# A change to a kernel

A Trainium2 kernel in Tile. Each change is traced through the code before it is run; then its result is given, and at the end why.

## The inputs

From the reference program:

~~~python
kernel_name = 'mk_macaron_d2_jaxref_r8_47e290'
~~~

The reference program's inputs, by name, type and shape:

~~~text
L0_attn_x: float32 [2, 1024, 128]
L0_attn_W_qkv: float32 [384, 128]
L0_attn_b_qkv: float32 [384]
L0_ffn_Win: float32 [128, 64]
L0_ffn_bin_: float32 [64]
L0_ffn_W1: float32 [64, 16]
L0_ffn_b1: float32 [64, 16]
L0_ffn_W2: float32 [64, 16]
L0_ffn_b2: float32 [64]
L0_ffn_Wout: float32 [64, 128]
L0_ffn_bout: float32 [128]
L1_attn_Wi_f: float32 [772, 128]
L1_attn_conv_w_f: float32 [512, 1, 4]
L1_attn_conv_b_f: float32 [512]
L1_attn_dt_bias_f: float32 [4]
L1_attn_A_log_f: float32 [4]
L1_attn_D_f: float32 [4]
L1_attn_norm_w_f: float32 [256]
L1_attn_Wo_f: float32 [128, 256]
L1_attn_Wi_b: float32 [772, 128]
L1_attn_conv_w_b: float32 [512, 1, 4]
L1_attn_conv_b_b: float32 [512]
L1_attn_dt_bias_b: float32 [4]
L1_attn_A_log_b: float32 [4]
L1_attn_D_b: float32 [4]
L1_attn_norm_w_b: float32 [256]
L1_attn_Wo_b: float32 [128, 256]
L1_ffn_gate_w: float32 [8, 128]
L1_ffn_w1: float32 [8, 128, 448]
L1_ffn_w2: float32 [8, 448, 128]
L1_ffn_w3: float32 [8, 128, 448]
~~~

## The kernel

This version passes the check below. Parts that the changes do not touch are left out, as marked.

~~~python
import math
from contextlib import ExitStack
from functools import partial
from itertools import chain
import numpy as np
import concourse.bass as bass
import concourse.tile as tile
from concourse import mybir
F32 = mybir.dt.float32
F32R = mybir.dt.float32r
I32 = mybir.dt.int32
AF = mybir.ActivationFunctionType
ALU = mybir.AluOpType
AX = mybir.AxisListType
PSUM = bass.MemoryType.PSUM
DRAM = bass.MemoryType.DRAM
B, T, D = 2, 1024, 128
NB = T // 128
E, CAP = 8, 320
NSLOT = E * CAP
FBS = (128, 128, 128, 64)
YB = 107
HOT = (6, 7)
WARM = 0
LOP = "PP"
KSE = "VAPP"
CHAIN = 3
NACT = 6
JORD = (4, 0, 5, 1, 6, 2, 7, 3)
EPS = 1e-5
SCALE = 1.0 / math.sqrt(8.0)
BOUND = 40.0
LG = "11"
RD = "11"
YF = "00"
YA = "00"
HP = "00"
AHEAD, CVP, LB, LC, SIDE0, SIDE = 1, 1, 1, 2, 4, 1
BUFS = dict(**{"as": 2}, raw=2, yg=3, rd=3, L=2, cth=1, xdt=2, xde=2, zs=2, ym=3, H=2, yT=2, xb=2, Gm=2, avs=1, o=2, mxq=1, sh=1, shh=1, shl=1)
SLOTS = (dict(xT="0", xn="1", cc="237"), dict(xT="4", xn="5", cc="689", r="68", sg="9", P="012374"))
E0 = dict(M="012345")
G1 = dict(A="6", B="7")
E1 = dict(M=("234567", "234567", "23567"))
L0 = dict(C="0", Q="1", T="1", R="2", Z="2", Y="3")
L1 = dict(C="4", Q="5", T="5", R="6", Z="6", Y="7")
H0 = dict(A="1")
H1 = dict(A="5")
P1 = dict(A="7")
F0 = dict(M="0123456")
F1 = dict(M=("01234567", "01234567", "01234567", "012345"), O="67")
def _bc(ap, shape):
    return ap.broadcast_to(shape)
class Net:
    def __init__(self, ctx, tc, I, out, stages=6):
        self.tc, self.nc, self.I, self.out, self.stages = tc, tc.nc, I, out, stages
        ec = ctx.enter_context
        pool = lambda st, name, **k: st.enter_context(tc.tile_pool(name=name, bufs=1, reuse_waits="tile", **k))
        self.cst = ec(tc.tile_pool(name="cst", bufs=1))
        self.sm = ec(tc.tile_pool(name="sm", bufs=2))
        self.dr = ec(tc.tile_pool(name="dr", bufs=1, space=DRAM))
        self.wp = pool(ctx, "wp")
        k4 = pool(ctx, "k4")
        A = ExitStack()
        self.big = pool(A, "att")
        with ExitStack() as S:
            self.ps, self.k4 = pool(S, "psA", space=PSUM), pool(S, "k4A")
            self.phase((dict(t="0123456789abc"),) * 2, False, A="012", B="34567")
            self.setup()
            self.run(self.ffn0(0, weights=self.ffnw))
            if stages > 1:
                self.attw()
                self.run(self.qkv(0))
            else:
                self.run(self.ffn0(1))
        self.k4 = k4
        if stages > 1:
            self.md = self.big2 = pool(A, "att2")
            with ExitStack() as S:
                self.ps = pool(S, "psB", space=PSUM)
                self.phase((dict(t="0123456"),) * 2, True, A="0", B="0")
                self.prep(0, 0)
                self.guard(0)
                self.attn(0, chain(self.clear(), self.ffn0(1), self.qkv(1)))
                self.prep(1, 0)
                self.guard(1)
                self.attn(1, self.early())
        A.close()
        P = ExitStack()
        self.ps = pool(P, "psC", space=PSUM)
        self.phase(SLOTS, False)
        self.big, self.mw, self.md = pool(ctx, "rest"), pool(ctx, "mw"), pool(ctx, "mdB")
        if stages > 3:
            self.moew()
        self.lnact = True
        pre = self.moe_pre if stages > 3 else None
        if stages > 2:
            self.go(1, G1, self.ffn0(1, pre))
        if stages > 3:
            self.go(0, E0, self.moe(0))
        if stages > 4:
            self.mambaw()
            self.go(1, E1, self.moe(1))
            self.banks[2:] = L0, L1
            self.go(0, H0, self.prelude(0))
            self.banks[1] = H1
            post = (lambda b, hot: [self.moe_pre(b, h, hot, True) for h in range(2)]) if stages > 5 else lambda b, hot: []
            self.mamba(0, [self.prelude(1)])
            self.banks[0] = H0
            self.mamba(1, post(0, ()))
            if stages > 5:
                self.go(1, P1, chain(*post(1, HOT)))
        elif stages > 3:
            self.go(0, {}, self.gather(0))
            self.go(1, E1, chain(self.moe(1), self.gather(1)))
        for b, f in enumerate((F0, F1)):
            if stages > 5:
                self.go(b, f, self.moe(b, HOT if b else ()))
                if b == 0:
                    self.go(b, f, self.gather(b))
            self.go(b, f, self.store(b))
        P.close()
    def go(self, b, banks, gen):
        self.banks[b] = banks
        for _ in gen:
            pass
    def store(self, b):
        for i in range(NB):
            self.nc.sync.dma_start(self.out[b, i * 128 : (i + 1) * 128, :], self.x[b][:, i, :])
            yield 0.2
    def early(self):
        if self.stages > 2:
            yield from self.ffn0(0, self.moe_pre if self.stages > 3 else None)
    def phase(self, slots, shadow, **banks):
        self.slots, self.shadow, self.banks, self.turn = slots, shadow, [banks, banks, {}, {}], {}
        self.wide = slots is SLOTS
        self.lnact = False
    @staticmethod
    def run(gen):
        for _ in gen:
            pass
    def pt(self, b, role, shape, name):
        q = self.banks[b].get(role) or self.banks[b]["M"]
        if not isinstance(q, str):
            q = q[min(self.step // 2, len(q) - 1)]
        k = self.turn[q] = self.turn.get(q, -1) + 1
        return self.ps.tile(shape, F32, name=name, tag="p" + q[k % len(q)], bufs=1)
    def t4(self, b, shape, name, role="t", dt=F32):
        q = self.slots[b].get(role) or self.slots[b]["t"]
        k = self.turn["s" + q] = self.turn.get("s" + q, -1) + 1
        c = q[k % len(q)]
        return (self.md if c in "789" and self.wide else self.k4).tile(shape, dt, name=name, tag="s" + c, bufs=1)
    def t1(self, b, shape, name, tag, dt=F32):
        return self.md.tile(shape, dt, name=name, tag=f"{tag}{b}", bufs=BUFS[tag])
    def ts(self, shape, name, b=0, dt=F32):
        n = math.prod(shape[1:])
        tag, bufs = ("ts1", 8) if n == 1 else ("ts16", 10) if n <= 16 else ("ts", 12)
        return self.sm.tile(shape, dt, name=name, tag=f"{tag}{b}", bufs=bufs)
    def ctile(self, name, shape, dt=F32):
        return self.cst.tile(shape, dt, name=name, tag=name)
    def cload(self, name, q=None, pool=None):
        ap = self.I[name]
        t = (pool or self.cst).tile(list(ap.shape), F32, name="c_" + name, tag="c_" + name)
        (q or self.nc.sync).dma_start(t, ap)
        return t
    def setup(self):
        nc, I = self.nc, self.I
        self.x, self.rt, self.lnout, self.lnh, self.ms, self.xc, self.cnt, self.sc, self.hot = [], {}, {}, {}, {}, {}, {}, {}, {}
        for b in range(B):
            self.x.append(self.ctile(f"x{b}", [128, NB, D]))
        self.loadx(0)
        self.fpk = self.wp.tile([128, 4, D], F32, name="fpk", tag="W2")
# ... lines 172 to 195 left out
        self.Xd = [self.dr.tile([NSLOT, D], F32, name=f"Xd{b}", tag=f"Xd{b}") for b in range(B)]
        self.vwd = self.dr.tile([len(HOT) * 2 * NB, 128], F32, name="vwd", tag="vwd")
        self.Yd = [self.dr.tile([NSLOT, D], F32, name=f"Yd{b}", tag=f"Yd{b}") for b in range(B)]
        self.gate = self.cload("gate", nc.scalar)
    def loadx(self, b):
        for h in range(2):
            rows = self.I["x"][b, h * 512 : (h + 1) * 512].rearrange("(i p) d -> p i d", p=128)
            self.nc.sync.dma_start(self.x[b][:, h * 4 : h * 4 + 4, :], rows)
    def warm(self):
        nc = self.nc
        z = self.t4(0, [128, 512], "z", dt=mybir.dt.bfloat16)
        nc.vector.memset(z, 0.0)
        for _ in range(WARM):
            nc.tensor.matmul(self.pt(0, "B", [128, 512], "pw"), z[:, 0:128], z, start=True, stop=True)
    def ffnw(self):
# ... lines 211 to 215 left out
        self.V = self.wp.tile([128, 8, D], F32, name="V", tag="W4")
# ... lines 217 to 231 left out
    def clear(self):
        nc = self.nc
        zz = self.t4(0, [128, 1024], "zz")
        nc.gpsimd.memset(zz, 0.0)
        for b in range(B):
            v = self.Xd[b].rearrange("(p r) d -> p (r d)", p=128)
            for s in range(0, 2560, 512):
                nc.sync.dma_start(v[:, s : s + 512], zz[:, 0:512])
            yield 1.0
    def mambaw(self):
        nc, I = self.nc, self.I
        self.wz = self.wp.tile([128, 512], F32, name="wz", tag="W2")
        nc.sync.dma_start(self.wz, I["wz"])
        nc.gpsimd.tensor_scalar(self.wz, self.wz, 0.5, 0.0, ALU.mult, ALU.add)
        self.wx = self.wp.tile([128, 2, 4, 128], F32, name="wx", tag="W4")
# ... lines 247 to 257 left out
        hb = self.mw.tile([128, 2, 8], F32, name="hb", tag="hb")
        nc.sync.dma_start(hb, I["headp"].partition_broadcast(128))
        self.dtb = hb[:, 0, :]
        self.Abc = self.mw.tile([128, 8], F32, name="Abc", tag="Abc")
# ... lines 262 to 264 left out
        self.Dg = self.mw.tile([128, 4, 128], F32, name="Dg", tag="Dg")
        for j in range(4):
            nc.gpsimd.tensor_scalar(self.Dg[:, j, :], self.ident, dc[:, j : j + 1], 0.0, ALU.mult, ALU.add)
        kr = self.mw.tile([128, 256], F32R, name="kr", tag="kr")
        kc = self.t1(1, [128, 256], "kc", "xdt")
        nc.sync.dma_start(kc, I["kmask"])
        nc.vector.tensor_copy(kr, kc)
        self.Kr = (kr[:, 0:128], kr[:, 128:256])
    def ln(self, b, h, half=False):
        nc = self.nc
        x = self.x[b]
        if self.lnh.get(b) is None:
            small = lambda name, w, n: self.sm.tile([128, NB] + w, F32, name=name, tag=f"{name}{b}", bufs=n)
            self.lnh[b] = small("st", [6], 2), small("mv", [2], 2), small("ve", [], 2), small("rs", [], 2), small("nm", [], 2)
            xT = None if half else self.t4(b, [128, T], "xT", "xT")
            self.lnout[b] = self.t4(b, [128, NB, D], "xn", "xn"), xT
            st, mv, ve, rs, nm = self.lnh[b]
        else:
            st, mv, ve, rs, nm = self.lnh[b]
            self.lnh[b] = None
        xn, xT = self.lnout[b]
        q = slice(h * 4, h * 4 + 4)
        for i in range(h * 4, h * 4 + 4):
            nc.vector.bn_stats(st[:, i, :], x[:, i, :])
            nc.vector.bn_aggr(mv[:, i, :], st[:, i, :])
        nc.vector.tensor_scalar(ve[:, q], mv[:, q, 1], EPS, None, ALU.add)
        nc.gpsimd.tensor_tensor(rs[:, q], ve[:, q], self.nhalf[:, q], ALU.pow)
        nc.vector.scalar_tensor_tensor(nm[:, q], mv[:, q, 0], -1.0, rs[:, q], ALU.mult, ALU.mult)
        for i in range(h * 4, h * 4 + 4):
            if not self.shadow and (i % 2 or self.lnact):
                nc.scalar.activation(xn[:, i, :], x[:, i, :], AF.Identity, bias=nm[:, i : i + 1], scale=rs[:, i : i + 1])
            else:
                nc.vector.tensor_scalar(xn[:, i, :], x[:, i, :], rs[:, i : i + 1], nm[:, i : i + 1], ALU.mult, ALU.add)
        yield 2.0
        pt = self.pt(b, "A", [128, 512], "pt")
        for i in range(4):
            nc.tensor.transpose(pt[:, i * 128 : (i + 1) * 128], xn[:, h * 4 + i, :], self.ident)
        if half:
            xT = self.lnout[b, h] = self.t1(b, [128, 512], "xTh", "L") if self.wide else self.t4(b, [128, 512], "xTh")
        else:
            xT = self.lnout[b, h] = xT[:, h * 512 : (h + 1) * 512]
        (nc.scalar.copy if h == 0 and not self.shadow else nc.vector.tensor_copy)(xT, pt)
        yield 1.0
    def proj(self, b, w, xT, n):
        ps = self.pt(b, "B", [128, 512], "proj")
        self.nc.tensor.matmul(ps, w, xT[:, n * 512 : (n + 1) * 512], start=True, stop=True)
        return ps
    def ffn0(self, b, then=None, weights=None):
        nc = self.nc
        for n in range(2):
            yield from self.ln(b, n)
        if weights:
            weights()
        fb = self.fbias[1 if self.shadow else 0]
        for n in range(2):
            xs = self.x[b][:, n * 4 : n * 4 + 4, :]
            nc.gpsimd.tensor_tensor(xs, xs, _bc(fb.unsqueeze(1), [128, 4, D]), ALU.add)
        xn, xT = self.lnout[b]
        x = self.x[b].rearrange("p i d -> p (i d)")
        for n in range(2):
            ps = self.proj(b, self.win2, xT, n)
            sg = self.t4(b, [128, 2, 512], "sg", "sg")
            s2 = sg[:, 0]
# ... lines 328 to 341 left out
            else:
# ... lines 343 to 345 left out
                def outs(r, w, last=False):
                    for i in range(4):
                        q = slice(i * 128, (i + 1) * 128)
                        nc.tensor.matmul(po[:, i, :], r[:, q], w, start=first[0], stop=last and i == 3)
                        first[0] = False
                for k, j in enumerate(JORD):
# ... lines 352 to 359 left out
                    if j < 8 - CHAIN:
                        outs(rj, self.V[:, j, :])
                    elif g is None:
                        g = sg[:, 1]
                        nc.vector.tensor_scalar(g, rj, self.w2c[:, j : j + 1], None, ALU.mult)
# ... lines 365 to 370 left out
            if then:
                yield from then(b, n)
    def attw(self):
        nc = self.nc
        self.wqkv = self.cload("wqkv", nc.scalar, self.big)
        self.bqk = self.cload("bqk", nc.scalar, self.big)
        self.bv = self.big.tile([128, D], F32, name="bv", tag="bv")
        nc.scalar.dma_start(self.bv, self.I["bv"].partition_broadcast(128))
        self.cs = self.cload("rope", nc.sync, self.big)
        qk = self.big.tile([128, 3, T], F32R, name="qk", tag="qk")
# ... lines 381 to 384 left out
        self.vaug = [self.big.tile([128, NB, 168], F32, name=f"va{b}", tag=f"va{b}") for b in range(B)]
# ... lines 386 to 388 left out
        self.shift = [self.dr.tile([32, T], F32, name=f"shift{b}", tag=f"shift{b}") for b in range(B)]
# ... lines 390 to 393 left out
    def flag(self):
# ... lines 395 to 409 left out
        fl = self.sm.tile([1, 1], I32, name="fl", tag="fl", bufs=1)
        nc.vector.tensor_scalar(fl, bm, (BOUND / (SCALE * (D + 1))) ** 2, None, ALU.is_gt)
        self.rv = nc.values_load(fl[0:1, 0:1], min_val=0, max_val=1)
    def qkv(self, b):
        nc = self.nc
        for n in range(2):
            yield from self.ln(b, n)
        xn, xT = self.lnout[b]
        hl = [[self.big.tile([128, T], F32R, name="hl", tag="hl", bufs=8) for _ in range(2)] for _ in range(2)]
        for n in range(2):
            sl = slice(n * 512, (n + 1) * 512)
            for t in (1, 0):
                hi, lo = hl[t]
                r = self.t4(b, [128, 2, 512], "r01")
                for c in range(2):
                    pp = self.proj(b, self.wqkv[:, 2 * t + c, :], xT, n)
                    nc.vector.scalar_tensor_tensor(
                        r[:, c], pp, self.bqk[:, 2 * t + c : 2 * t + c + 1], self.cs[:, c, sl], ALU.add, ALU.mult
# ... lines 428 to 438 left out
        for n in range(2):
            pv = self.pt(b, "B", [128, 4, D], "pv")
            for i in range(4):
                q = n * 4 + i
                nc.tensor.matmul(pv[:, i, :], xT[:, q * 128 : (q + 1) * 128], self.wqkv[:, 4, :], start=True, stop=True)
                nc.vector.tensor_add(
                    va[:, q, 0:144].rearrange("p (h c) -> p h c", c=9)[:, :, 0:8],
# ... lines 446 to 449 left out
    def guard(self, b):
        nc, tc = self.nc, self.tc
        with tc.If(self.rv > 0):
            if True:
                q, k = (self.t4(b, [128, T], "rot") for _ in range(2))
                for r, (hi, lo) in zip((q, k), self.split[b]):
                    nc.vector.tensor_add(r, hi, lo)
                mxq = self.t1(b, [128, 16, NB], "mxq", "mxq")
                qm = self.t4(b, [128, T], "qm")
                for h in range(16):
                    nc.vector.tensor_scalar(qm, q, self.headm[:, h : h + 1], None, ALU.mult)
                    for i in range(NB):
                        mh = self.ts([128, 2], "mh")
                        for n in range(2):
# ... lines 464 to 474 left out
                for h in range(16):
                    for t, s in enumerate((shh, shl)):
                        nc.sync.dma_start(
                            self.shift[b][2 * h + t, :].rearrange("(i q) -> i q", q=128),
                            s.bitcast(F32)[h * NB : (h + 1) * NB, :],
                        )
    def prep(self, b, hg):
# ... lines 482 to 489 left out
        kS = self.big2.tile([128, 4, T], F32R, name="kS", tag="kS", bufs=2)
# ... lines 491 to 498 left out
    def shifts(self, b, hg):
        self.nc.sync.dma_start(self.ready[0].bitcast(F32)[96:104, :], self.shift[b][hg * 8 : hg * 8 + 8, :])
        return self.ready
    def attn(self, b, side):
        nc, tc = self.nc, self.tc
        va = self.vaug[b]
        S = {0: self.shifts(b, 0)}
        U = [(hg, n, kb) for hg in range(4) for n in range(2) for kb in range(NB)]
        P, av = {}, {}
        def scores(u):
            hg, n, kb = U[u]
            qS, kS = S[hg]
            P[u] = self.big2.tile([128, 4, 512], F32, name="P", tag="P", bufs=2)
            for pr in range(2):
                sc = self.ps.tile([128, 2, 512], F32, name="sc", tag="p2", bufs=3)
# ... lines 514 to 522 left out
        def values(u):
            hg, n, kb = U[u]
            if kb == 0:
                av[hg, n] = self.ps.tile([128, 512], F32, name="av", tag="av", bufs=1)
            p = P.pop(u)
            for h in range(4):
                c0 = (hg * 4 + h) * 9
                nc.tensor.matmul(
# ... lines 531 to 533 left out
                    start=(kb == 0),
                    stop=(kb == NB - 1),
                    tile_position=(0, h * 32),
                )
# ... lines 538 to 541 left out
        def finish(u):
            hg, n, kb = U[u]
            avs = av.pop((hg, n))
            pT = self.ps.tile([128, 2, 512], F32, name="pT", tag="p2", bufs=3)
# ... lines 546 to 548 left out
            rin = self.sm.tile([128, 4, 4, 1], F32, name="rin", tag="rin", bufs=2)
# ... lines 550 to 555 left out
        with tc.manual_schedule(engines={mybir.EngineType.PE, mybir.EngineType.Activation}):
            for u in range(len(U) + 2):
                if u < len(U):
                    hg, n, kb = U[u]
                    if n == 0 and kb == 2 and hg < 3:
                        self.prep(b, hg + 1)
                        S[hg + 1] = self.shifts(b, hg + 1)
                    scores(u)
                if 0 <= u - 1 < len(U):
                    values(u - 1)
                if u >= 2 and U[u - 2][2] == NB - 1:
                    finish(u - 2)
        with tc.high_priority(offset=tc.cur_priority - p0):
            self.run(side)
    def moew(self):
        nc = self.nc
        self.w13h, self.w13l = [], []
        self.w2 = self.big.tile([128, E, 4, D], F32, name="w2", tag="w2")
# ... lines 574 to 576 left out
        for e in range(E):
            t = self.big.tile([128, 2, 896], F32R, name="w13", tag=f"w13{e}")
            h, l = t[:, 0], t[:, 1]
            for k, c0 in enumerate(range(0, 896, 256)):
                c1 = min(c0 + 256, 896)
                raw = self.t1(1, [128, c1 - c0], "raw", ("xdt", "xde", "zs")[(4 * e + k) % 3])
                nc.sync.dma_start(raw, self.I["w13"][:, e, c0:c1])
                hk, lk = h[:, c0:c1], l[:, c0:c1]
# ... lines 585 to 589 left out
                else:
# ... lines 591 to 593 left out
                    nc.vector.tensor_sub(lk, raw, hk.bitcast(F32))
            self.w13h.append(h), self.w13l.append(l)
    def route(self, b, h, hot):
        lim = float(hot[0] * CAP if hot else NSLOT)
        nc = self.nc
        xT = self.lnout[b, h]
        sh3 = [128, 4, E]
        pl = self.pt(b, "A", sh3, "pl")
        for i in range(4):
            nc.tensor.matmul(pl[:, i, :], xT[:, i * 128 : (i + 1) * 128], self.gate, start=True, stop=True)
        st = lambda name, shape=sh3, dt=F32: self.ts(shape, name, b, dt)
        mx = st("lmx", [128, 4, 1])
        nc.vector.tensor_reduce(mx, pl, AX.X, ALU.max)
# ... lines 607 to 616 left out
        desc = self.desc.rearrange("p (i e) -> p i e", e=E)
        ohs, ms = [], []
        cur = p
        for k in range(2):
# ... lines 621 to 628 left out
            nc.vector.tensor_tensor(oh, eq, _bc(mm, sh3), ALU.is_equal)
            ohs.append(oh), ms.append(m)
            if k == 0:
                cur = st("p2")
                nc.vector.scalar_tensor_tensor(cur, oh, -2.0, p, ALU.mult, ALU.add)
        small = lambda name, w, dt=F32, n=1: self.sm.tile([128] + w, dt, name=name, tag=f"{name}{b}", bufs=n)
        if h == 0:
            self.rt[b] = small("ix", [2, NB], I32), small("ixg", [2, NB], I32), small("wk", [2, NB])
            self.hot[b] = small("dk", [2, NB]), small("mk", [2, NB])
            self.cnt[b] = small("cnt", [E, 4])
        ix, ixg, wk = self.rt[b]
        M = st("M", [128, E, 4])
# ... lines 641 to 668 left out
        nc.vector.tensor_copy(ixg[:, :, q], dg)
        if hot:
            dk, mk = self.hot[b]
            nc.gpsimd.tensor_copy(dk[:, :, q], d)
            for k in range(2):
                nc.gpsimd.tensor_scalar(mk[:, k, q], ms[k].rearrange("p i o -> p (i o)"), 0.5, 0.0, ALU.mult, ALU.add)
            dw = st("dw", [128, 2, 4])
        else:
# ... lines 677 to 679 left out
        for k in range(2):
            nc.vector.tensor_mul(wk[:, k, q], d[:, k], ms[k].rearrange("p i o -> p (i o)"))
        yield 1.0
    def onehot(self, b, hot):
        nc = self.nc
        dk, mk = self.hot[b]
        vw = self.ts([128, len(hot), 2, NB], "vw", b)
        for n, e in enumerate(hot):
            a = self.ts([128, 2, NB], "hota", b)
            nc.vector.tensor_scalar(a, dk, float(e * CAP), None, ALU.is_ge)
            nc.vector.scalar_tensor_tensor(a, dk, float((e + 1) * CAP), a, ALU.is_lt, ALU.mult)
            for c, m in enumerate((dk, mk)):
                t = self.ts([128, 2, NB], "hott", b)
                nc.vector.tensor_mul(t, a, m)
                nc.vector.tensor_add(vw[:, n, c, :], t[:, 0], t[:, 1])
        w = len(hot) * 2 * NB
        pv = self.pt(b, "M", [w, 128], "pvw")
        nc.tensor.transpose(pv, vw.rearrange("p n c i -> p (n c i)"), self.ident)
        row = self.t1(b, [w, 128], "vwT", "yT")
        nc.vector.tensor_copy(row, pv)
        nc.sync.dma_start(self.vwd, row)
        rows = self.vwd.rearrange("(n c h i) t -> n c h (i t)", n=len(hot), c=2, h=2)
        P = self.P = {e: [self.t4(b, [YB, T], "P", "P") for _ in range(3)] for e in hot}
        loads = [(n, h) for n in range(len(hot)) for h in range(2)]
        vu = {}
        def load(n, h):
            vu[n, h] = [self.t1(0, [YB, 512], "vb", tag) for tag in ("rd", "L")]
            for c, t in enumerate(vu[n, h]):
                nc.sync.dma_start(t, rows[n, c, h].partition_broadcast(YB))
        load(*loads[0])
        yield
        for k, (n, h) in enumerate(loads):
            v, u = vu[n, h]
            if k + 1 < len(loads):
                load(*loads[k + 1])
            for j in range(3):
                o = P[hot[n]][j][:, h * 512 : (h + 1) * 512]
                ins = nc.vector.tensor_scalar(o, v, self.slot[:YB, n, j : j + 1], None, ALU.is_equal)
                self.tc.keep_in_program_order(ins)
                nc.gpsimd.tensor_mul(o, o, u)
                yield
    def moe_pre(self, b, h, hot=(), full=False):
        nc, tc = self.nc, self.tc
        yield from self.ln(b, h, not full)
        yield from self.route(b, h, hot)
        xn = self.lnout[b][0]
        ix = self.rt[b][0]
        if h == 0:
            self.sc[b] = []
        for i in range(h * 4, h * 4 + 4):
            for k in range(2):
                ins = nc.gpsimd.indirect_dma_start(
                    out=self.Xd[b],
                    out_offset=bass.IndirectOffsetOnAxis(ap=ix[:, k, i : i + 1], axis=0),
                    in_=xn[:, i, :],
                    in_offset=None,
                    bounds_check=NSLOT - 1,
                    oob_is_err=False,
                )
                for q in self.sc[b]:
                    tc.declare_no_dep(ins.ins, q.ins, reason="the rows of a scatter are disjoint")
                self.sc[b].append(ins)
            yield 2.2
    def moe(self, b, hot=()):
        nc = self.nc
        xs, gs = {}, {}
        def mm(ps, e, c0, n=128):
            w = slice(c0, c0 + n)
            wh, wl, (xh, xl) = self.w13h[e], self.w13l[e], xs[e]
            nc.tensor.matmul(ps, wh[:, w], xh, start=True, stop=False)
            nc.tensor.matmul(ps, wh[:, w], xl, start=False, stop=False)
            nc.tensor.matmul(ps, wl[:, w], xh, start=False, stop=True)
        def gated(th, u, p1, p3):
            nc.scalar.activation(th, p1, AF.Tanh)
            nc.vector.scalar_tensor_tensor(u, th, 1.0, p3, ALU.add, ALU.mult)
            nc.vector.tensor_mul(u, u, p1)
        def block(e, f):
            p1, p3 = self.pt(b, "M", [128, CAP], "ph1"), self.pt(b, "M", [128, CAP], "ph3")
            mm(p1, e, (0, 128, 512)[f])
            mm(p3, e, (256, 384, 640)[f])
            u = self.t1(b, [128, CAP], "u", ("xdt", "xde", "zs")[f])
            gated(self.t1(b, [128, CAP], "th", "ym"), u, p1, p3)
            gs.setdefault(e, []).append(u)
        def tail(e):
            p = self.pt(b, "M", [128, CAP], "pht")
            mm(p, e, 768)
            th = self.t1(b, [128, CAP], "th", "ym")
            if e % 2 == 0:
                gs["t"] = self.t1(b, [128, CAP], "u", "H")
            u = gs["t"]
            gs[e].append(u)
            r, q = slice(64 * (e % 2), 64 * (e % 2) + 64), slice(64 - 64 * (e % 2), 128 - 64 * (e % 2))
            gated(th[r], u[r], p[r], p[q])
        self.step = 0
        self.xload(b, 0, xs)
        side = self.onehot(b, hot) if hot else iter(())
        for e in range(E):
            self.step = e
            block(e, 0)
            if e != 1:
                next(side, None)
            yield 1.4
            if e > 0:
                self.yout(b, e - 1, gs, hot)
            if hot and e == hot[0]:
                yield from self.gather(b)
            if e < E - 1:
                self.xload(b, e + 1, xs)
            yield 2.0
            for f in (1, 2):
                block(e, f)
                if e > 0:
                    next(side, None)
                yield 1.4
            tail(e)
            yield 0.7
        self.yout(b, E - 1, gs, hot)
        if hot:
            for h in range(2):
                xs = self.x[b][:, h * 4 : h * 4 + 4, :]
                nc.vector.tensor_add(xs, xs, self.acc[h])
        yield 4.0
    def gather(self, b, blocks=range(NB)):
        nc = self.nc
        Yd = self.Yd[b]
        ix, ixg, wk = self.rt[b]
        for i in blocks:
            for k in range(2):
                yg = self.t1(b, [128, D], "yg", "yg")
                nc.gpsimd.indirect_dma_start(
                    out=yg,
                    out_offset=None,
                    in_=Yd,
                    in_offset=bass.IndirectOffsetOnAxis(ap=ixg[:, k, i : i + 1], axis=0),
                    bounds_check=NSLOT - 1,
                    oob_is_err=False,
                )
                xi = self.x[b][:, i, :]
                nc.vector.scalar_tensor_tensor(xi, yg, wk[:, k, i : i + 1], xi, ALU.mult, ALU.add)
            yield 2.2
    def xload(self, b, e, xs):
# ... lines 821 to 834 left out
        xs[e] = xh, xl
    def yout(self, b, e, gs, hot=()):
        nc = self.nc
        Yd = self.Yd[b]
        py = self.pt(b, "X", [YB, 3, D], "py")
# ... lines 840 to 854 left out
        nc.scalar.copy(y, py)
        if e in hot:
            if e == hot[0]:
                self.acc = [self.pt(b, "O", [128, 4, D], "acc") for _ in range(2)]
            for h in range(2):
                for i in range(4):
                    for j in range(3):
                        q = h * 512 + i * 128
                        nc.tensor.matmul(
                            self.acc[h][:, i, :],
                            self.P[e][j][:, q : q + 128],
                            y[:, j, :],
                            start=(e == hot[0] and i + j == 0),
                            stop=(e == hot[-1] and i == 3 and j == 2),
                        )
            return
# ... lines 871 to 873 left out
    def conv(self, d, qt, xT):
        nc = self.nc
        W = T // 4
        cc = self.t4(d, [128, 4, W], "cc", "cc")
        t0 = qt * W
        edge = qt == (0 if d == 0 else 3)
        w0, wn = (t0, W) if edge else (t0 - 3 if d == 0 else t0, W + 3)
        o0 = t0 - w0
        for j in range(4):
            ps = self.pt(2 + d, "C", [128, wn], "pcv")
            nc.tensor.matmul(ps, self.wx[:, d, j, :], xT[:, w0 : w0 + wn], start=True, stop=True)
            c = cc[:, j, :]
            cw = self.convw[:, d, j]
            nc.scalar.activation(c, ps[:, o0 : o0 + W], AF.Identity, bias=self.convb[:, d, j], scale=cw[:, 3:4])
            for k in range(3):
                s = 3 - k
                if not edge:
                    o, i_ = c, ps[:, 3 - s : 3 - s + W] if d == 0 else ps[:, s : s + W]
                elif d == 0:
                    o, i_ = c[:, s:], ps[:, : W - s]
                else:
                    o, i_ = c[:, : W - s], ps[:, s:W]
                nc.vector.scalar_tensor_tensor(o, i_, cw[:, k : k + 1], o, ALU.mult, ALU.add)
            if j % 2:
                th = self.t1(d, [128, 2, W], "cth", "rd")
                c = cc[:, j - 1 : j + 1, :]
                nc.scalar.activation(th, c, AF.Tanh)
                nc.vector.scalar_tensor_tensor(c, th, 1.0, c, ALU.add, ALU.mult)
        return cc
    def steps(self, b, n):
        nc, sm = self.nc, self.sm
        xT = self.lnout[b][1]
        sh = [128, NB, 8]
        mt = lambda name, shape, dt=F32: sm.tile(shape, dt, name=name, tag=f"{name}{b}", bufs=1)
        if self.ms.get(b) is None:
            self.ms[b] = mt("dt", sh), mt("dAs", [128, NB, 2, 8]), mt("ee", [128, 3, 2, NB, 4])
        dt, dAs, ee = self.ms[b]
        hh = [128, 4, 8]
        dA, dAr = self.ts(hh, "dA", b), self.ts(hh, "dAr", b, F32R)
        k = slice(n * 4, n * 4 + 4)
        pd = self.pt(b, "A", hh, "pd")
        for i in range(4):
            c = n * 4 + i
            nc.tensor.matmul(pd[:, i, :], xT[:, c * 128 : (c + 1) * 128], self.wdt, start=True, stop=True)
        v = self.ts(hh, "dv", b)
        nc.vector.tensor_tensor(v, pd, _bc(self.dtb.unsqueeze(1), hh), ALU.add)
        yield 1.0
        a = self.ts(hh, "da", b)
        nc.vector.scalar_tensor_tensor(a, v, -1.0, v, ALU.mult, ALU.max)
        e = self.ts(hh, "de", b)
        nc.scalar.activation(e, a, AF.Exp, scale=-1.0)
        z = self.ts(hh, "dz", b)
        nc.vector.tensor_scalar(z, e, 2.0, None, ALU.add)
        nc.vector.reciprocal(z, z)
        nc.vector.tensor_mul(z, z, e)
        w = self.ts(hh, "dw", b)
        nc.vector.tensor_mul(w, z, z)
        q = self.ts(hh, "dq", b)
        nc.vector.tensor_scalar(q, w, 2.0 / 15.0, None, ALU.mult)
        for m in (13, 11, 9, 7, 5, 3):
            nc.vector.scalar_tensor_tensor(q, q, 2.0 / m, w, ALU.add, ALU.mult)
        nc.vector.scalar_tensor_tensor(q, q, 2.0, z, ALU.add, ALU.mult)
        nc.vector.scalar_tensor_tensor(dt[:, k], v, 0.0, q, ALU.max, ALU.add)
        nc.vector.tensor_tensor(dA, dt[:, k], _bc(self.Abc.unsqueeze(1), hh), ALU.mult)
        nc.vector.tensor_copy(dAr, dA)
        nc.gpsimd.tensor_copy(dAs[:, k, 0, :], dAr.bitcast(F32))
        nc.vector.tensor_sub(dAs[:, k, 1, :], dA, dAr.bitcast(F32))
        yield 4.0
        pc = self.pt(b, "A", [128, 3, 2, 4, 4], "pc")
        for d in range(2):
            r = dA[:, :, 4 * d : 4 * d + 4]
            nc.tensor.matmul(pc[:, 0, d], self.Ule if d == 0 else self.Lge, r, start=True, stop=True)
            nc.tensor.matmul(pc[:, 1, d], self.Kr[d].bitcast(F32), r, start=True, stop=True)
            nc.tensor.matmul(pc[:, 2, d], self.ones, r, start=True, stop=True)
        for j in range(3):
            nc.scalar.activation(ee[:, j, :, k, :], pc[:, j], AF.Exp)
        for d in range(2):
            nc.vector.tensor_mul(ee[:, 1, d, k], ee[:, 1, d, k], dt[:, k, 4 * d : 4 * d + 4])
        yield 1.0
    def rates(self, d, a, msk):
        four = [128, 4, 128]
        if RD[d] == "1":
            rd = self.t1(d, four, "rd", "rd")
            s = self.t1(d, [128, 4], "as", "as")
            self.nc.gpsimd.tensor_add(s, a[:, 0], a[:, 1])
            self.nc.gpsimd.tensor_tensor(rd, _bc(msk.unsqueeze(1), four), _bc(s.unsqueeze(2), four), ALU.mult)
            return [(self.Kr[d].bitcast(F32), rd)]
        rds = []
        for q in range(2):
            rd = self.t1(d, four, "rd", "rd", F32R)
            self.nc.gpsimd.tensor_tensor(rd, _bc(msk.unsqueeze(1), four), _bc(a[:, q].unsqueeze(2), four), ALU.mult)
            rds.append((self.Kr[d], rd))
        return rds
    def prelude(self, b):
        self.ms[b] = None
        for h in (1, 0):
            yield from self.gather(b, range(h * 4 + 3, h * 4 - 1, -1))
            yield from self.ln(b, h)
            yield from self.steps(b, h)
    def mamba(self, b, sides):
        nc = self.nc
        sides = chain(*sides)
        xT = self.lnout[b][1]
        dt, dAs, ee = self.ms[b]
        xc = [{}, {}]
        s4 = [128, 4, 64]
        H = [None, None]
        A, Bs = {}, {}
        def on(flags, d):
            return flags[d] == "1"
        def ch(i, d):
            return i if d == 0 else NB - 1 - i
        def part_a(i, d):
            ci = ch(i, d)
            x0, x1, Bc, Cc = (xc[d][ci // 2][:, j, (ci % 2) * 128 : (ci % 2 + 1) * 128] for j in range(4))
            pt = self.pt(2 + d, "Q", [128, 512], "ptm")
            for j, s in enumerate((x0, x1, Bc)):
                nc.tensor.transpose(pt[:, j * 128 : (j + 1) * 128], s, self.ident)
            nc.tensor.matmul(pt[:, 384:512], Bc, Cc, start=True, stop=True)
            xb = self.t1(d, [128, 384], "xb", "xb")
            nc.scalar.copy(xb, pt[:, 0:384])
            msk = self.Ule if d == 0 else self.Lge
            Gm = self.t1(d, [128, 1, 128], "Gm", "Gm")
            nc.vector.tensor_mul(Gm[:, 0, :], pt[:, 384:512], msk)
            four = [128, 4, 128]
            rds = self.rates(d, dAs[:, ci, :, 4 * d : 4 * d + 4], msk)
            pD = self.pt(2 + d, "R", [128, 512], "pD")
            for q, (kr, rd) in enumerate(rds):
                nc.tensor.matmul(pD, kr, rd.rearrange("p h t -> p (h t)"), start=(q == 0), stop=(q == len(rds) - 1))
            L = self.t1(d, [128, 4, 128], "L", "L")
            nc.scalar.activation(L.rearrange("p h t -> p (h t)"), pD, AF.Exp)
            (nc.gpsimd if on(LG, d) else nc.vector).tensor_tensor(L, L, _bc(Gm, [128, 4, 128]), ALU.mult)
            xt = xb[:, 0:256].rearrange("p (h c) -> p h c", h=4)
            bch = lambda ap: _bc(ap.unsqueeze(2), s4)
            xdt = self.t1(d, s4, "xdt", "xdt")
            for h in range(4):
                nc.scalar.activation(xdt[:, h], xt[:, h], AF.Copy, scale=dt[:, ci, 4 * d + h : 4 * d + h + 1])
            xde = self.t1(d, s4, "xde", "xde")
            nc.gpsimd.tensor_tensor(xde, xt, bch(ee[:, 1, d, ci]), ALU.mult)
            A[i, d] = L, xb, xdt, xde, x0, x1, Cc
        def part_b(i, d):
            ci = ch(i, d)
            L, xb, xdt, xde, x0, x1, Cc = A.pop((i, d))
            fl = lambda t: t.rearrange("p h c -> p (h c)")
            bch = lambda ap: _bc(ap.unsqueeze(2), s4)
            pz = self.pt(2 + d, "Z", [128, 2, 256], "pzh")
            nc.tensor.matmul(pz[:, 0], xT[:, ci * 128 : (ci + 1) * 128], self.wz[:, d * 256 : (d + 1) * 256], start=True, stop=True)
            zs = self.t1(d, [128, 256], "zs", "zs")
            nc.scalar.activation(zs, pz[:, 0], AF.Tanh)
            nc.vector.scalar_tensor_tensor(zs, zs, 1.0, pz[:, 0], ALU.add, ALU.mult)
            py = self.pt(2 + d, "Y", [128, 2, 4, 64], "pym")
            for j, xj in enumerate((x0, x1)):
                nc.tensor.matmul(py[:, 0, 2 * j : 2 * j + 2, :], xj, self.Dg[:, 2 * d + j, :], start=(j == 0), stop=False)
            for h in range(4):
                nc.tensor.matmul(py[:, 0, h, :], L[:, h, :], xdt[:, h, :], start=False, stop=(h == 3))
            y = self.t1(d, s4, "ym", "ym")
            if i > 0:
                nc.tensor.matmul(fl(py[:, 1]), Cc, fl(H[d]), start=True, stop=True)
                if on(YA, d):
                    for h in range(4):
                        nc.scalar.activation(y[:, h], py[:, 1, h], AF.Copy, scale=ee[:, 0, d, ci, h : h + 1])
                else:
                    nc.vector.tensor_tensor(y, py[:, 1], bch(ee[:, 0, d, ci]), ALU.mult)
                nc.vector.tensor_add(y, y, py[:, 0])
            else:
                nc.scalar.copy(y, py[:, 0])
            if i < NB - 1:
                nc.tensor.matmul(pz[:, 1], xb[:, 256:384], fl(xde), start=True, stop=not (on(HP, d) and i > 0))
                Hn = self.t1(d, s4, "H", "H")
                if i == 0:
                    nc.vector.tensor_copy(fl(Hn), pz[:, 1])
                else:
                    nc.gpsimd.tensor_tensor(Hn, H[d], bch(ee[:, 2, d, ci]), ALU.mult)
                    if on(HP, d):
                        nc.tensor.matmul(pz[:, 1], self.ident, fl(Hn), start=False, stop=True)
                        nc.scalar.copy(fl(Hn), pz[:, 1])
                    else:
                        nc.vector.tensor_add(fl(Hn), fl(Hn), pz[:, 1])
                H[d] = Hn
            yf = fl(y)
            (nc.gpsimd if on(YF, d) else nc.vector).tensor_tensor(yf, yf, zs, ALU.mult)
            ss = self.ts([128, 1], "ss", d)
            nc.scalar.activation(fl(py[:, 0]), yf, AF.Square, accum_out=ss)
            rs = self.ts([128, 1], "rsm", d)
            nc.vector.tensor_scalar(ss, ss, 4.0 / 256.0, 4.0 * EPS, ALU.mult, ALU.add)
            nc.gpsimd.tensor_tensor(rs, ss, self.nhalf[:, 0:1], ALU.pow)
            Bs[i, d] = yf, rs
        def part_c(i, d):
            ci = ch(i, d)
            yf, rs = Bs.pop((i, d))
            pT = self.pt(2 + d, "T", [128, 3, 128], "pTm")
            for j in range(2):
                nc.tensor.transpose(pT[:, j, :], yf[:, j * 128 : (j + 1) * 128], self.ident)
            yT = self.t1(d, [128, 2, 128], "yT", "yT")
            nc.scalar.copy(yT, pT[:, 0:2, :])
            for j in range(2):
                nc.tensor.matmul(pT[:, 2, :], yT[:, j, :], self.wo[:, d, j, :], start=(j == 0), stop=(j == 1))
            xi = self.x[b][:, ci, :]
            nc.vector.scalar_tensor_tensor(xi, pT[:, 2, :], rs, xi, ALU.mult, ALU.add)
        S = [(i, d) for i in range(NB) for d in (1, 0)]
        def cv(i, d):
            if i < NB:
                q = ch(i, d) // 2
                xc[d][q] = self.conv(d, q, xT)
        for i in range(0, 2 * AHEAD, 2):
            for d in (1, 0):
                cv(i, d)
        for k in range(len(S) + LC):
            if 0 <= k - LC:
                part_c(*S[k - LC])
            if 0 <= k - LB < len(S):
                part_b(*S[k - LB])
            if k < len(S):
                i, d = S[k]
                part_a(i, d)
                if i % 2 == CVP:
                    cv(i - i % 2 + 2 * AHEAD, d)
            if k >= SIDE0 and k % SIDE == 0:
                next(sides, None)
        self.run(sides)
def _consts():
    f = np.float32
    i = np.arange(128)
    k, m = i[:, None], i[None, :]
    ident = (k == m).astype(f)
    ule = (k <= m).astype(f)
    lge = (k >= m).astype(f)
    kgt = (k > m).astype(f)
    klt = (k < m).astype(f)
    um1 = ule - 1
    ones = np.ones((128, 128), f)
    headm = (k // 8 == np.arange(16)[None, :]).astype(f)
    scanm = np.broadcast_to((np.arange(32) % 4 != 0).astype(f), (128, 32))
    desc = np.broadcast_to((8 - np.arange(32) % 8).astype(f), (128, 32))
    soff = np.broadcast_to(((np.arange(32) // 4) * CAP - 1).astype(f), (128, 32))
    row = np.where(i < 96, (i % 32) // 8, np.where(i < 104, (i - 96) // 2, 9))
    hsel = (row[:, None] == np.arange(4)[None, :]).astype(f)
    s0 = np.array([0, YB, CAP - YB])
    slot = np.array(HOT)[None, :, None] * CAP + s0[None, None, :] + i[:, None, None]
    slot[: 3 * YB - CAP, :, 2] = -1
    slot = slot.reshape(128, 6).astype(f)
    return np.concatenate([kgt, klt], 1), np.concatenate([ident, ule, lge, um1, ones, headm, scanm, desc, soff, hsel, slot], 1)
def _rope():
    f = np.float32
    freqs = (f(1.0) / np.power(f(10000.0), np.arange(0, 8, 2, dtype=f) / f(8))).astype(f)
    ang = (np.arange(T, dtype=f)[:, None] * freqs[None, :]).astype(f)
    cos, sin = np.cos(ang).astype(f), np.sin(ang).astype(f)
    ch = np.arange(128)
    i = (ch % 8) // 2
    c = cos[:, i].T
    s = sin[:, i].T * np.where(ch % 2 == 0, f(-1), f(1))[:, None]
    return np.stack([c, s], 1).astype(f)
def _arrays(inp):
    g = {k: np.asarray(v) for k, v in inp.items()}
    A = {}
# ... lines 1129 to 1132 left out
    A["win2"] = np.concatenate([Win, Win], 1)
    two = lambda a: np.concatenate([a[:, :8], a[:, 8:]], 0)
    b = g["L0_ffn_bin_"][:, None]
    b2 = g["L0_ffn_b2"][:, None]
# ... lines 1137 to 1167 left out
    A["wdt"] = np.concatenate([w[768:].T for w in Wi], 1)
    cv = []
    for s in "fb":
        w = g[f"L1_attn_conv_w_{s}"].reshape(4, 128, 4)
        c = g[f"L1_attn_conv_b_{s}"].reshape(4, 128, 1)
        cv.append(np.concatenate([w, c], 2).transpose(1, 0, 2))
    A["mconv"] = np.stack(cv, 1)
    A["normw"] = np.stack([g[f"L1_attn_norm_w_{s}"].reshape(2, 128).T for s in "fb"], 1)
    A["wo"] = np.stack([g[f"L1_attn_Wo_{s}"].T.reshape(2, 128, 128).transpose(1, 0, 2) for s in "fb"], 1)
# ... lines 1177 to 1179 left out
def build(nc, arrays, stages=6):
    I = {
        k: nc.dram_tensor(f"in_{k}_dram", v.shape, mybir.dt.from_np(v.dtype), kind="ExternalInput").ap()
        for k, v in arrays.items()
    }
    out = nc.dram_tensor("out_0_dram", (B, T, D), F32, kind="ExternalOutput").ap()
    with tile.TileContext(nc, schedule_with_timeline_sim=True) as tc, ExitStack() as ctx:
        Net(ctx, tc, I, out, stages)
def kernel(**inputs):
    import concourse.bacc as bacc
    from concourse.bass_utils import run_bass_kernel_spmd
    A = _arrays(inputs)
    nc = bacc.Bacc("TRN2", target_bir_lowering=False, num_devices=1)
    build(nc, A)
    r = run_bass_kernel_spmd(nc, [{f"in_{k}_dram": v for k, v in A.items()}], core_ids=[0])
    return r.results[0]["out_0_dram"]
~~~

## The check

Each version is built for the chip and then run in the instruction-level simulator with its race detector on. The run must end, and the outputs must be finite and agree with the reference within bounds. A version can fail by a data race, a semaphore race, a deadlock, NaN or inf, wrong values, a read of memory that it has not written, or a refusal by the build. The simulator fills memory that was never written with NaN and refuses most reads of bytes that still belong to an earlier tile. Tile gives a tile its slot at its first write; tiles of one tag take their slots in the order in which the code first writes them, while other ready work may be reordered; a deadlock over slots is found when the kernel is built. The race detector takes semaphore waits and drains, with what follows from them, as order. Queue order serves between TensorE's matmuls and transposes, except in the row-tile case below; on another engine it does not order a compute instruction's write after an earlier compute instruction's read, whatever the distance. It also counts as data races, when nothing orders them, two engines on one PSUM bank and 32-partition quadrant, reads included; two matmuls from different row tiles of one tiling mode into one bank and quadrant; and two Pool instructions in which different Q7 cores both read or both write the same 16 partitions, the cores being counted from each operand's start partition. A wait on an engine's compute instruction covers its earlier compute instructions. Most reads of SBUF or PSUM bytes last written under another tensor's name are refused, padding included.

## Change 1, to the kernel above

~~~diff
--- before.py
+++ after.py
@@ -35,7 +35,9 @@
 YF = "00"
 YA = "00"
 HP = "00"
-AHEAD, CVP, LB, LC, SIDE0, SIDE = 1, 1, 1, 2, 4, 1
+AHEAD, CVP, LB, LC = 1, 1, 2, 4
+TICKS = 2
+PRE1 = 16
 BUFS = dict(**{"as": 2}, raw=2, yg=3, rd=3, L=2, cth=1, xdt=2, xde=2, zs=2, ym=3, H=2, yT=2, xb=2, Gm=2, avs=1, o=2, mxq=1, sh=1, shh=1, shl=1)
 SLOTS = (dict(xT="0", xn="1", cc="237"), dict(xT="4", xn="5", cc="689", r="68", sg="9", P="012374"))
 E0 = dict(M="012345")
@@ -103,12 +105,9 @@
             self.banks[2:] = L0, L1
             self.go(0, H0, self.prelude(0))
             self.banks[1] = H1
-            post = (lambda b, hot: [self.moe_pre(b, h, hot, True) for h in range(2)]) if stages > 5 else lambda b, hot: []
-            self.mamba(0, [self.prelude(1)])
-            self.banks[0] = H0
-            self.mamba(1, post(0, ()))
+            self.scan(stages > 5)
             if stages > 5:
-                self.go(1, P1, chain(*post(1, HOT)))
+                self.go(1, P1, self.post(1, HOT))
         elif stages > 3:
             self.go(0, {}, self.gather(0))
             self.go(1, E1, chain(self.moe(1), self.gather(1)))
@@ -970,12 +969,12 @@
             yield from self.gather(b, range(h * 4 + 3, h * 4 - 1, -1))
             yield from self.ln(b, h)
             yield from self.steps(b, h)
-    def mamba(self, b, sides):
-        nc = self.nc
-        sides = chain(*sides)
-        xT = self.lnout[b][1]
-        dt, dAs, ee = self.ms[b]
-        xc = [{}, {}]
+    def post(self, b, hot=()):
+        for h in range(2):
+            yield from self.moe_pre(b, h, hot, True)
+    def scan(self, post):
+        nc = self.nc
+        xc = {}
         s4 = [128, 4, 64]
         H = [None, None]
         A, Bs = {}, {}
@@ -983,9 +982,10 @@
             return flags[d] == "1"
         def ch(i, d):
             return i if d == 0 else NB - 1 - i
-        def part_a(i, d):
+        def part_a(b, i, d):
+            dt, dAs, ee = self.ms[b]
             ci = ch(i, d)
-            x0, x1, Bc, Cc = (xc[d][ci // 2][:, j, (ci % 2) * 128 : (ci % 2 + 1) * 128] for j in range(4))
+            x0, x1, Bc, Cc = (xc[b, d, ci // 2][:, j, (ci % 2) * 128 : (ci % 2 + 1) * 128] for j in range(4))
             pt = self.pt(2 + d, "Q", [128, 512], "ptm")
             for j, s in enumerate((x0, x1, Bc)):
                 nc.tensor.transpose(pt[:, j * 128 : (j + 1) * 128], s, self.ident)
@@ -1010,10 +1010,11 @@
                 nc.scalar.activation(xdt[:, h], xt[:, h], AF.Copy, scale=dt[:, ci, 4 * d + h : 4 * d + h + 1])
             xde = self.t1(d, s4, "xde", "xde")
             nc.gpsimd.tensor_tensor(xde, xt, bch(ee[:, 1, d, ci]), ALU.mult)
-            A[i, d] = L, xb, xdt, xde, x0, x1, Cc
-        def part_b(i, d):
+            A[b, i, d] = L, xb, xdt, xde, x0, x1, Cc
+        def part_b(b, i, d):
+            ee, xT = self.ms[b][2], self.lnout[b][1]
             ci = ch(i, d)
-            L, xb, xdt, xde, x0, x1, Cc = A.pop((i, d))
+            L, xb, xdt, xde, x0, x1, Cc = A.pop((b, i, d))
             fl = lambda t: t.rearrange("p h c -> p (h c)")
             bch = lambda ap: _bc(ap.unsqueeze(2), s4)
             pz = self.pt(2 + d, "Z", [128, 2, 256], "pzh")
@@ -1057,10 +1058,10 @@
             rs = self.ts([128, 1], "rsm", d)
             nc.vector.tensor_scalar(ss, ss, 4.0 / 256.0, 4.0 * EPS, ALU.mult, ALU.add)
             nc.gpsimd.tensor_tensor(rs, ss, self.nhalf[:, 0:1], ALU.pow)
-            Bs[i, d] = yf, rs
-        def part_c(i, d):
+            Bs[b, i, d] = yf, rs
+        def part_c(b, i, d):
             ci = ch(i, d)
-            yf, rs = Bs.pop((i, d))
+            yf, rs = Bs.pop((b, i, d))
             pT = self.pt(2 + d, "T", [128, 3, 128], "pTm")
             for j in range(2):
                 nc.tensor.transpose(pT[:, j, :], yf[:, j * 128 : (j + 1) * 128], self.ident)
@@ -1070,27 +1071,40 @@
                 nc.tensor.matmul(pT[:, 2, :], yT[:, j, :], self.wo[:, d, j, :], start=(j == 0), stop=(j == 1))
             xi = self.x[b][:, ci, :]
             nc.vector.scalar_tensor_tensor(xi, pT[:, 2, :], rs, xi, ALU.mult, ALU.add)
-        S = [(i, d) for i in range(NB) for d in (1, 0)]
-        def cv(i, d):
-            if i < NB:
+        S = [(b, i, d) for b in range(B) for i in range(NB) for d in (1, 0)]
+        def cv(k):
+            if k < len(S):
+                b, i, d = S[k]
                 q = ch(i, d) // 2
-                xc[d][q] = self.conv(d, q, xT)
-        for i in range(0, 2 * AHEAD, 2):
-            for d in (1, 0):
-                cv(i, d)
+                xc[b, d, q] = self.conv(d, q, self.lnout[b][1])
+        sides = [self.prelude(1)]
+        def tick():
+            for _ in range(TICKS):
+                if sides and next(sides[0], None) is None:
+                    sides.pop(0)
+        for k in range(0, 4 * AHEAD, 4):
+            cv(k)
+            cv(k + 1)
         for k in range(len(S) + LC):
+            if k == PRE1:
+                for g in sides:
+                    self.run(g)
+                sides = []
             if 0 <= k - LC:
                 part_c(*S[k - LC])
+                if k - LC == len(S) // 2 - 1 and post:
+                    sides.append(self.post(0))
+                    self.banks[0] = H0
             if 0 <= k - LB < len(S):
                 part_b(*S[k - LB])
             if k < len(S):
-                i, d = S[k]
-                part_a(i, d)
+                part_a(*S[k])
+                i = S[k][1]
                 if i % 2 == CVP:
-                    cv(i - i % 2 + 2 * AHEAD, d)
-            if k >= SIDE0 and k % SIDE == 0:
-                next(sides, None)
-        self.run(sides)
+                    cv(k - 2 * (i % 2) + 4 * AHEAD)
+            tick()
+        for g in sides:
+            self.run(g)
 def _consts():
     f = np.float32
     i = np.arange(128)
~~~

### Trace

1. The hunks in order.
 - Constants: `LB, LC` go from 1, 2 to 2, 4. `TICKS = 2` and `PRE1 = 16` replace `SIDE0, SIDE`. No tile shape or `BUFS` entry changes.
 - `__init__`: two `mamba` calls become `self.scan(stages > 5)`, and `chain(*post(1, HOT))` becomes `self.post(1, HOT)`.
 - `post` becomes a generator method over `moe_pre(b, h, hot, True)`. `scan(post)` replaces `mamba`, and `xc` becomes one dict.
 - `part_a` takes `b`, reads `self.ms[b]` and `xc[b, d, ci // 2]`, and stores `A[b, i, d]`.
 - `part_b` reads `self.ms[b][2]` and `self.lnout[b][1]` when called. `Bs` is keyed with `b`, and `part_c` follows.
 - Main loop: `S` has 32 entries over both batches, and `cv(k)` takes an index. Side generators advance in `tick`. At k = 16 the sides are drained, and at `k - LC == 15` `post(0)` is appended.

2. Names. `post` inside `scan` is the boolean parameter, while `self.post(0)` is the method. No printed attribute named `post` or `scan` hides them. `sides = []` at k = 16 rebinds a local that `tick` reads through its closure. `tick` itself only calls `pop` and never assigns it, so it sees the new list. `part_b` needs only `ee`, `xT`, `H` and what `A` holds, and `dt` is used only in `part_a`, which unpacks it. Names resolve.

3. Loop indices. `S[0]=(0,0,1)`, `S[1]=(0,0,0)`, `S[15]=(0,7,0)`, `S[16]=(1,0,1)`, `S[31]=(1,7,0)`. The start `range(0, 4, 4)` gives `cv(0)`, `cv(1)`: d=1 with q=3, and d=0 with q=0. For odd i the call is `cv(k - 2 + 4)` = `cv(k+2)`, which is the same d at i+1. At k=2 this is `S[4]=(0,2,1)`, q = 5//2 = 2, and `part_a` at k=4 reads `xc[0,1,2]`, then also at k=6 with chunk 4, q=2. At k=30, `cv(32)` is skipped. The loop runs to k=35, where `part_c(*S[31])` runs. Every entry passes a, b and c once.

4. Is batch 1's xT written before its first conv? That conv is `cv(16)` at k=14, which reads `self.lnout[1][1]` columns 768 to 1023. `cv(17)` at k=15 reads columns 0 to 255. Both come before the drain at k=16, so only ticks can help. `prelude(1)` yields, per half, 4 in `gather`, 2 in `ln` and 3 in `steps`: 9, so 18 in all. The h=1 copy into xT precedes yield 6, and the h=0 copy precedes yield 15. Ticks give 2 per k, so 28 calls fit before k=14. The generator ends at the 19th call, in the tick of k=9. All its yields are numbers, so `is None` cannot pop it early. Both halves and `self.ms[1]` exist in time, and the drain finds nothing left.

5. Could `part_b` of batch 0 see a replaced xT? It ends at k=17 (`S[15]`). `post(0)` starts in the tick of k=19, and only then does `ln(0, 0)` set a new `self.lnout[0]` in tags s0 and s1. The old xT's readers (the `pd` matmul in `steps`, conv and the `pz` matmul) precede the new first write in code. `self.x[0]` is complete: `part_c(14)` ran at k=18, and `part_c(15)` runs just before the append. Then `ln` reads final values.

6. Slots for tiles alive between a and b. `L`, `xb`, `xdt`, `xde` have 2 buffers per d. `part_a(j)` writes them, `part_b(j)` reads them at k=j+2, and in that iteration `part_b` comes before `part_a(j+2)` of the same d. One generation is live, so even one buffer would be deadlock-free. `rd` with 3 is shared with `cth`; each is finished inside `part_a` or `conv`.

7. Slots between b and c. `ym` is written at k=j+2 and read by the transposes at k=j+4. `part_c(j)` precedes `part_b(j+2)` in that iteration, so one of 3 is live. `rs` and `ss` take 2 of the 8 `ts1` buffers per `part_b`, and `rs` is read before the next pair of that d. The printed side tiles of width above one that `self.ts` makes go to `ts16` or `ts`. The strings formed are `ts10`, `ts11`, `ts160`, `ts161`, `ts0` and `ts1`, all distinct.

8. `H` with 2 buffers: `Hn` reads the older one, so two are live, which fits. At i=7 none is made. Batch 1 at i=0 skips the `Cc` matmul with `H[d]` and takes `tensor_copy` from `pz[:, 1]`, so no state leaks from batch 0.

9. `cc` has three slots per d ("237", "689"), and the turn counter runs through both batches. Tile q is written at i=2q-1 and last read by `part_b` of i=2q+1, at loop position i=2q+2. The fourth tile after it in its rotation (same slot, q+3) is written at i=2q+5. Across the batch edge: batch 0's last tile for d=1 is read at k=16, while the tile that reuses its slot is made at k=26. No cycle.

10. PSUM tags, one buffer each. For d=0: Q and T on p1, R and Z on p2, Y on p3, C on p0. Each tile is made and last touched inside one call: `pcv` in `conv`, `pt` and `pD` in `part_a`, `pz` and `py` (the `Square` output included) in `part_b`, `pT` in `part_c`. Side tiles `pt`, `pd`, `pc` on p1 or p5 are consumed before the next yield. `pl` in `route` has left-out readers, so whether a yield lies between cannot be told; nothing printed shows one before the reduce. The longer lag keeps no PSUM tile alive.

11. Does the new interleaving raise bank or Pool races? Every access is through Tile tiles, which supply the waits. The Trainium skill page on PSUM demands guarding by bank and quadrant; separate tags here sit in separate banks, and same-tag tiles are serialised by slot release. The only dropped dependencies are `declare_no_dep` among scatters of one batch, into `self.Xd[0]`, with a fresh `self.sc[0]` list at h=0. Nothing about which scatters pair changes.

12. Side state. `self.lnh`, `self.rt`, `self.cnt` and `self.sc` are keyed by batch. `prelude(1)` is over by k=9 and `post(0)` begins at k=19, so the two never overlap. `post(0)` rewrites `ix0`, whose old reader `gather(0)` ran in `prelude(0)`. `banks[0]` is `H0` already, and `banks[1]` is `H1` until `P1` for `post(1, HOT)` after the loop.

13. Operands and space: every instruction keeps its engine, shape, memory and dtype, and no tag, size or buffer count grows. Arithmetic per chunk keeps its order, including the updates of `x`: on one chunk each `part_c` adds in program order, and the sequence (i, then d 1, 0) is as before.

14. Weighing: no fault was found. The riskiest new access is batch 1's conv at k=14 and 15, ahead of the k=16 drain; it is closed by `for _ in range(TICKS)`, which ends the 18 yields by k=9. The second is `ln(0, 0)` overwriting s0, closed by `k - LC == len(S) // 2 - 1`. What remains is the unseen part of `route`. The forecast is a pass.

Verdict before the run: it passes the check (chance of passing: 90 in 100).

### Result

The version passed the check.

## Why change 1 passed

A near version read memory that it had not written, or went out of bounds:

~~~text
RuntimeError: Attempt to read data for sbuf tensor ee_7693 (id: 1061) accessed memory that's uninitialized
~~~

From that version to this one:

~~~diff
--- before.py
+++ after.py
@@ -37,6 +37,6 @@
 HP = "00"
 AHEAD, CVP, LB, LC = 1, 1, 2, 4
-TICKS = 1
-PRE1=26
+TICKS = 2
+PRE1 = 16
 BUFS = dict(**{"as": 2}, raw=2, yg=3, rd=3, L=2, cth=1, xdt=2, xde=2, zs=2, ym=3, H=2, yT=2, xb=2, Gm=2, avs=1, o=2, mxq=1, sh=1, shh=1, shl=1)
 SLOTS = (dict(xT="0", xn="1", cc="237"), dict(xT="4", xn="5", cc="689", r="68", sg="9", P="012374"))
@@ -46,5 +46,5 @@
 L0 = dict(C="0", Q="1", T="1", R="2", Z="2", Y="3")
 L1 = dict(C="4", Q="5", T="5", R="6", Z="6", Y="7")
-H0 = dict(A="0")
+H0 = dict(A="1")
 H1 = dict(A="5")
 P1 = dict(A="7")
~~~

Batch 1's scan must not read `dt`, `dAs` or `ee` before `prelude(1)` has traced their writes. `prelude(1)` has 18 yields: per half, 4 from `gather`, 2 from `ln`, 3 from `steps`. Half 1 comes first, so `ee` for chunks 0 to 3 is written only in the 18th call. The first reader of those chunks is `part_a(*S[17])` at k=17, with `S[17]` = (1, 0, 0) and chunk 0, through `bch(ee[:, 1, d, ci])`.

With `TICKS = 2` the 18th call falls in the tick of k=8. `if k == PRE1:` with `PRE1 = 16` would also drain the generator before that read.

The near version had `TICKS = 1` and `PRE1=26`. Before `part_a` at k=17 only the ticks of k=0 to 16 had run, 17 calls. Call 15 had written xT's first half and call 17 `dt` and `dAs`, but `ee` waited for call 18, and the drain came nine trips too late. The message names `ee_7693` as uninitialized. It does not name the reader; `part_a` at k=17 is the likely one. The rule comes from the code (a read traced before its write has nothing to wait for) and from the message.

On a chip. No chip run of this version is shown, and a pass in the simulator leaves that open.

The trace in hindsight. The forecast was right. Step 4 decided it: its count of 18 yields, ending with the 19th call at k=9, is correct and covers `ee` as well as xT, though step 14 names only the conv at k=14 and 15 as the riskiest access.

Step 9 is false twice. "The fourth tile after it in its rotation" is the third, q+3, with three slots. "the tile that reuses its slot is made at k=26" should be k=22. The order still holds, since the last read is at k=16.

Step 12 is false in "`ix0`, whose old reader `gather(0)`": `gather` indexes with `ixg`; `ix` is read by the scatter in `moe_pre`.

Step 10 left a doubt on the unprinted part of `route`; the pass shows that no deadlock over slots came of it when the kernel was built.

To carry over. When a producer generator is advanced by ticks inside a consumer loop, count the calls made before each first read of every tile it writes, the last-written one included, and check where the forced drain falls relative to that read.
